# A change to a kernel

A Trainium2 kernel in raw Bass. Each change is traced through the code before it is run; then its result is given, and at the end why.

## The inputs

The reference program's inputs, by name, type and shape:

~~~text
x: float32 [4, 512, 1024]
ctx_4096: float32 [4, 64, 1024]
g_xattn: float32 [1]
g_ffn: float32 [1]
L0_xattn_Wq: float32 [1024, 4096]
L0_xattn_bq: float32 [4096]
L0_xattn_Wkv: float32 [1024, 2048]
L0_xattn_bkv: float32 [2048]
L0_xattn_Wo: float32 [4096, 1024]
L0_xattn_bo: float32 [1024]
L0_ffn_w12: float32 [2048, 1024]
L0_ffn_b12: float32 [2048]
L0_ffn_w3: float32 [1024, 1024]
L0_ffn_b3: float32 [1024]
~~~

## The kernel

This version passes the check below. Parts that the changes do not touch are left out, as marked.

~~~python
from contextlib import ExitStack
import numpy as np
import concourse.bass as bass
from concourse import mybir
F32 = mybir.dt.float32
F32R = mybir.dt.float32r
ALU = mybir.AluOpType
ACT = mybir.ActivationFunctionType
AX = mybir.AxisListType
P = 128
BATCH, SEQ, HID = 4, 512, 1024
KEYS = 64
HEADS, GROUPS, HDIM = 32, 8, 128
GH = HEADS // GROUPS
PASSES = 2
PB = BATCH // PASSES
PTOK = PB * SEQ
TILES = PTOK // P
BT = SEQ // P
MC = HID // P
FF = 1024
FC = FF // P
HK = GH * KEYS
KC = HK // P
PK = PB * KEYS
HALF = 512
KVJ = 2 * GROUPS
KV_RING = 4
EPS = 1e-5
SCALE = 1.0 / float(np.sqrt(HDIM))
W_KV = KVJ
W_LN = 2 * TILES
W_C, W_M, W_V = 2, GH * 2, PB * KC * 2
W_G = W_C + W_M + W_V
W_PASS = 2 * W_LN + GROUPS * W_G
W_HI_PASS = 2 * W_LN + GROUPS * (W_M + W_V)
G_BANKS = [4, 5] + [0, 1, 2, 3] * (W_M // 4) + [0, 1, 4, 5] * (W_V // 4)
LN2_BANKS = [0, 1, 2, 3] * (W_LN // 8) + [0, 1, 4, 5] * (W_LN // 8)
OPENING = ([("M", n) for n in range(4)] + [("C", n) for n in range(W_C)]
           + [item for t in range(4) for item in (("M", 4 + t), ("T", 2 * t), ("T", 2 * t + 1))])
FIRST = OPENING + [("T", n) for n in range(W_LN // 2, W_LN)] + [("V", n) for n in range(W_V)]
FIRST_BANKS = ([2, 3, 0, 1, 4, 5] + [2, 3, 0, 1] * ((len(OPENING) - 6) // 4)
# ... lines 43 to 48 stand in the diff
RES = 3
F2N = 2 * TILES
T_PASS = GROUPS * TILES + F2N
ST_PASS = GROUPS * TILES
def w_at(q, g, n):
    return q * W_PASS + g * W_G + (W_KV + n + W_LN)
def w_first(q, n):
    return q * W_PASS + (W_KV + n)
def w_ln2(q, n):
    return q * W_PASS + (W_KV + n + W_LN + GROUPS * W_G)
def hi_at(q, g, n):
    return q * W_HI_PASS + g * (W_M + W_V) + (n + W_LN)
def hi_first(q, n):
    return q * W_HI_PASS + sum(kind != "C" for kind, _ in FIRST[:n])
def hi_ln2(q, n):
    return q * W_HI_PASS + (n + W_LN + GROUPS * (W_M + W_V))
def freed(banks, n):
    same = [k for k in range(n) if banks[k] == banks[n]]
    return same[-1] + 1 if same else None
# ... lines 68 to 74 left out
def build(nc, x, ctx_t, g_xattn, g_ffn, wq_t, bq, wkv, bkv, wo, bo, w12, b12, w3, b3, ident_in, out):
    with ExitStack() as stack:
        sem = lambda name: stack.enter_context(nc.semaphore(name))
        bank = lambda name: stack.enter_context(nc.psum_tensor(name, [P, HALF], F32))
        KB = 1024
# ... lines 80 to 83 left out
        def at(name, shape, dt, offset=None):
            size = 4 * int(np.prod(shape[1:]))
            start = top[0] if offset is None else offset
            if offset is None:
                top[0] += -(-size // 32) * 32
            assert start + size <= SIZE, name
            return nc.alloc_sbuf_tensor_at(name, shape, dt, offset=base + start)
        xt_hi = at("xt_hi", [P, MC, PTOK], F32R)
        xt_lo = at("xt_lo", [P, MC, PTOK], F32R)
        work_at = top[0]
# ... lines 94 to 96 left out
        acc = at("acc", [P, TILES, HID], F32)
# ... lines 98 to 109 left out
        bkv_sb = at("bkv_sb", [P, KVJ], F32)
# ... lines 111 to 116 left out
        rstd = at("rstd", [P, TILES], F32)
        square_sum = at("square_sum", [P, TILES], F32)
        shift = at("shift", [P, TILES], F32)
        row_max = at("row_max", [P, 2, GH], F32)
        row_sum = at("row_sum", [P, 2, GH], F32)
        wkv_sb = at("wkv_sb", [P, KVJ, HID], F32, 0)
        wkv_hi = at("wkv_hi", [P, KV_RING, HID], F32R, work_at)
        wkv_lo = at("wkv_lo", [P, KV_RING, HID], F32R, work_at + 16 * KB)
# ... lines 125 to 131 stand in the diff
        w12_lo = at("w12_lo", [P, 2, MC, P], F32R, attn_at + 40 * KB)
        w12_raw = at("w12_raw", [P, 2, HID], F32, wo_at + 8 * KB)
        silu_sb = at("silu_sb", [P, 2, HALF], F32, tmp_at)
        hid_sb = at("hid_sb", [P, 2, HALF], F32, tmp_at + 4 * KB)
        w3_raw = at("w3_raw", [P, HALF], F32, tmp_at + 8 * KB)
        resid = at("resid", [P, RES, HALF], F32, tmp_at + 3 * KB)
        m_hi = work_hi[:, 0:MC * PB * HK].rearrange("p (c b k) -> p c b k", c=MC, b=PB)
        m_lo = work_lo[:, 0:MC * PB * HK].rearrange("p (c b k) -> p c b k", c=MC, b=PB)
        v_hi = work_hi[:, MC * PB * HK:].rearrange("p (b c n) -> p b c n", b=PB, c=KC)
        v_lo = work_lo[:, MC * PB * HK:].rearrange("p (b c n) -> p b c n", b=PB, c=KC)
# ... lines 142 to 145 left out
        x_norm = wo_sb
        ps_w = [bank("ps_w0"), bank("ps_w1")]
        ps_s = [bank("ps_s0"), bank("ps_s1")]
        ps_t = [bank("ps_t0"), bank("ps_t1")]
        wide = ps_w + ps_s + ps_t
        ps_o = [bank("ps_o0"), bank("ps_o1")]
        kv_dram = nc.dram_tensor("kv_scratch", (2, GROUPS, PASSES, P, PK), F32, kind="Internal").ap()
        x1_dram = nc.dram_tensor("x1_scratch", (BATCH * SEQ, HID), F32, kind="Internal").ap()
        kv_store = kv_dram.rearrange("k g q p m -> (k g) p q m")
        kv_load = kv_dram.rearrange("k g q p m -> (g q) p k m")
        x_tiles = x.rearrange("(q t p) n -> q t p n", q=PASSES, p=P)
        x1_tiles = x1_dram.rearrange("(q t p) n -> q t p n", q=PASSES, p=P)
        out_tiles = out.rearrange("(q t p) n -> q t p n", q=PASSES, p=P)
        wq_v = wq_t.rearrange("(g h p) n -> g p h n", g=GROUPS, p=P)
        wo_v = wo.rearrange("(g h p) n -> g p h n", g=GROUPS, p=P)
# ... lines 161 to 164 left out
        ctx_in = [sem("ctx_in0"), sem("ctx_in1")]
        ctx_hi_ready = sem("ctx_hi_ready")
        ctx_ready = sem("ctx_ready")
# ... lines 168 to 174 stand in the diff
        bias_added = sem("bias_added")
        x1_stored = sem("x1_stored")
        wq_in = sem("wq_in")
# ... lines 178 to 180 left out
        averaged = sem("averaged")
        squared = sem("squared")
        stats_ready = sem("stats_ready")
# ... lines 184 to 190 stand in the diff
        s_ready = sem("s_ready")
        s_free = sem("s_free")
        maxed = sem("maxed")
# ... lines 194 to 200 left out
        t_free = sem("t_free")
        o_ready = sem("o_ready")
        o_free = sem("o_free")
# ... lines 204 to 215 left out
        hid_ready = sem("hid_ready")
        hid_hi = sem("hid_hi")
        hid_lo = sem("hid_lo")
# ... lines 219 to 222 left out
        def alone(eng):
            eng.sem_inc(passed, 1)
# ... lines 225 to 227 left out
        def _(sp):
            half_ctx = MC // 2
            for s in range(KV_RING):
# ... lines 231 to 239 left out
            with sp.Fori(1, KVJ // KV_RING) as i:
                for s in range(KV_RING):
                    sp.wait_ge(wkv_hi_ready[s], i)
# ... lines 243 to 250 stand in the diff
                    alone(sp)
                    sp.dma_start(wo_sb[:, 2 * k:2 * k + 2, :], wo_v[0, :, 2 * k:2 * k + 2, :])\
                        .then_inc(wo_in[k], 16)
                with sp.Fori(1, GROUPS) as g:
                    sp.wait_ge(w_ready, w_at(q, g, -W_V))
                    sp.dma_start(wq_sb[:, :, :], wq_v[g]).then_inc(wq_in, 16)
                    sp.wait_ge(w_ready, w_at(q, g, 0))
                    sp.dma_start(kvg[:, :, :], kv_load[g * PASSES + q]).then_inc(kvg_in, 16)
# ... lines 259 to 265 left out
                sp.wait_ge(w_ready, w_at(q, GROUPS - 1, W_G))
# ... lines 267 to 280 left out
                sp.wait_ge(hid_lo, (q + 1) * (2 * FC) + CREDIT)
# ... lines 282 to 297 left out
        def _(pool):
            pool.sem_inc(half_over, LOADS)
            pool.sem_inc(pass_over, 1)
            for u in range(2):
                pool.sem_inc(w12_ready[u], 1)
            pool.sem_inc(w3_ready, 1)
            def split_wkv_lo(j, s):
                pool.wait_ge(wkv_hi_ready[s], j)
                alone(pool)
                nc.gpsimd.tensor_tensor(wkv_lo[:, s, :],
                                        wkv_sb[:, bass.ds((j - 1) * KV_RING + s, 1), :]
# ... lines 309 to 319 stand in the diff
                                        ALU.subtract).then_inc(wkv_ready[s], 1)
            with pool.Fori(0, KVJ // KV_RING - 1) as i:
                for s in range(KV_RING):
# ... lines 323 to 325 left out
            for s in range(KV_RING):
                store_kv(KVJ // KV_RING - 1, s)
            pool.wait_ge(tanh_ready, 1)
            def add_bias(q, which):
                pool.wait_ge(brow_in, q * 32 + (16 * which + 16))
                alone(pool)
                nc.gpsimd.tensor_scalar(bias_row[:, :], bias_row[:, :], tanh_g[:, which:which + 1], None,
# ... lines 333 to 339 stand in the diff
                        pool.wait_ge(bias_added, q * (2 * TILES) + (TILES + t + 1))
                        alone(pool)
                        pool.dma_start(x1_tiles[q, t], acc[:, t, :]).then_inc(x1_stored, 16)
# ... lines 343 to 351 left out
            with pool.Fori(0, PASSES) as q:
# ... lines 353 to 358 left out
                for n in range(F2N):
# ... lines 360 to 366 left out
                    pool.wait_ge(t_free, q * T_PASS + (ST_PASS + n + 1 + CREDIT))
                    alone(pool)
                    if TILES <= n < TILES + LOADS:
                        pool.sem_inc(half_over, 1)
# ... lines 371 to 375 left out
                pool.sem_inc(pass_over, 1)
        @block.tensor
        def _(pe):
            def three_pass(ps, w_hi_ap, w_lo_ap, m_hi_ap, m_lo_ap, first, last):
                pe.matmul(ps, w_hi_ap, m_hi_ap, start=first, stop=False)
                pe.matmul(ps, w_hi_ap, m_lo_ap, start=False, stop=False)
                return pe.matmul(ps, w_lo_ap, m_hi_ap, start=False, stop=last)
            pe.wait_ge(ctx_ready, 1)
            with pe.Fori(0, KVJ // KV_RING) as i:
                for s in range(KV_RING):
                    pe.wait_ge(wkv_ready[s], i + 1)
                    pe.wait_ge(w_free, i * KV_RING + (s + 1))
# ... lines 388 to 394 stand in the diff
            pe.wait_ge(consts_in, 48)
            def transposed(ps, which, n):
                t, half = divmod(n, 2)
                for k in range(4):
                    c = 4 * half + k
                    mm = pe.transpose(ps[:, k * P:(k + 1) * P],
# ... lines 401 to 409 stand in the diff
                    h = 2 * n + k
                    mm = pe.matmul(ps[:, k * PK:(k + 1) * PK], bqg[:, h:h + 1].to_broadcast([P, P]),
                                   kvg[:, 0, :], start=True, stop=True)
                mm.then_inc(w_ready, 1)
            def key_product(ps, n):
                h, c4 = divmod(n, 2)
                for k in range(4):
                    c = 4 * c4 + k
                    mm = pe.matmul(ps[:, k * PK:(k + 1) * PK], wq_sb[:, h, c * P:(c + 1) * P],
                                   kvg[:, 0, :], start=True, stop=True)
                mm.then_inc(w_ready, 1)
            def value_product(ps, n):
                k, b, half = n // (2 * PB), n // 2 % PB, n % 2
                for u in range(2):
                    mm = pe.matmul(ps[u * KEYS:(u + 1) * KEYS, :], kvg[:, 1, b * KEYS:(b + 1) * KEYS],
                                   wo_sb[:, 2 * k + u, half * HALF:(half + 1) * HALF],
                                   start=True, stop=True)
                mm.then_inc(w_ready, 1)
            def first_items(q, start, count):
                for pos in range(start, start + count):
# ... lines 430 to 442 stand in the diff
                    if kind == "T":
                        transposed(ps, 0, n)
                    else:
                        {"C": score_bias, "M": key_product, "V": value_product}[kind](ps, n)
# ... lines 447 to 455 stand in the diff
                    pe.wait_ge(t_free, q * T_PASS + g * TILES + CREDIT)
                return wide[G_BANKS[n]]
            def scores(q, g, t):
                b = t // BT
                tok = slice(t * P, (t + 1) * P)
                pe.wait_ge(s_free, q * ST_PASS + g * TILES + (t + 1))
                for c in range(MC):
                    mm = three_pass(ps_s[t % 2][:, 0:HK], xt_hi[:, c, tok], xt_lo[:, c, tok],
                                    m_hi[:, c, b, :], m_lo[:, c, b, :], c == 0, c == MC - 1)
                mm.then_inc(s_ready, 1)
            def transpose_probs(q, g, t):
                pe.wait_ge(probs_ready, q * ST_PASS + g * TILES + (t + 1))
                pe.wait_ge(t_free, q * T_PASS + g * TILES + (t + 1))
                for k in range(KC):
                    mm = pe.transpose(ps_t[t % 2][:, k * P:(k + 1) * P], probs[:, t % 3, k * P:(k + 1) * P],
                                      ident[:, :])
                mm.then_inc(t_ready, 1)
            def attend(q, g, t):
                b = t // BT
                pe.wait_ge(t_free, q * T_PASS + g * TILES + (t + 1 + CREDIT))
                for half in range(2):
                    cols = slice(half * HALF, (half + 1) * HALF)
                    pe.wait_ge(o_free, q * (2 * ST_PASS) + g * (2 * TILES) + (2 * t + half + 1))
                    for k in range(KC):
                        mm = three_pass(ps_o[half][:, :], pt_hi[:, t % 2, k, :], pt_lo[:, t % 2, k, :],
                                        v_hi[:, b, k, cols], v_lo[:, b, k, cols], k == 0, k == KC - 1)
                    mm.then_inc(o_ready, 1)
            def hidden(q, f, k, woven=None):
                tok = slice(k * HALF, (k + 1) * HALF)
                for u in range(2):
                    if k == 0:
                        pe.wait_ge(w12_ready[u], q * FC + (f + 2))
                    if woven and u == 1:
                        pe.wait_ge(o_free, (q + 1) * (2 * ST_PASS) + CREDIT)
                    pe.wait_ge((silu_ready, hid_ready)[u], q * (2 * FC) + f * 2 + (k + 1))
                    for c in range(MC):
                        mm = three_pass((ps_s, ps_o)[u][k][:, :], w12_hi[:, u, c, :], w12_lo[:, u, c, :],
                                        xt_hi[:, c, tok], xt_lo[:, c, tok], c == 0, c == MC - 1)
                        if c == MC - 1:
                            mm.then_inc((gate_ready, lin_ready)[u], 1)
                        if woven and (u, c) in woven:
                            transpose_tokens(q, woven[(u, c)])
            with pe.Fori(0, PASSES) as q:
                def step(g):
                    pe.wait_ge(kvg_in, q * (32 * GROUPS) + (g * 32 + 32))
                    for n in range(W_C):
                        score_bias(wide_bank(q, g, n), n)
                    pe.wait_ge(wq_in, q * (16 * GROUPS) + (g * 16 + 16))
                    for n in range(W_M):
                        key_product(wide_bank(q, g, W_C + n), n)
                    for n in range(W_V):
                        if n % (W_V // 2) == 0:
                            pe.wait_ge(wo_in[n // (W_V // 2)], q * (16 * GROUPS) + (g * 16 + 16))
                        value_product(wide_bank(q, g, W_C + W_M + n), n)
                def stream(g, first, last):
                    if first:
# ... lines 512 to 547 stand in the diff
                    hidden(q, f, 1)
                pe.wait_ge(w3_ready, (q + 1) * FC)
                pe.wait_ge(hid_lo, (q + 1) * (2 * FC) + (CREDIT - 2))
                for n in range(F2N):
# ... lines 552 to 555 left out
                    pe.wait_ge(t_free, q * T_PASS + (ST_PASS + n + 1))
                    tok = slice(t * P, (t + 1) * P)
                    w3_hi_half, w3_lo_half = ((w3a_hi, w3a_lo), (w3b_hi, w3b_lo))[half]
                    if n == 1:
                        pe.wait_ge(hid_lo, (q + 1) * (2 * FC) + CREDIT)
                    for f in range(FC):
                        if n == 0 and f == FC - 1:
                            pe.wait_ge(w3_ready, (q + 1) * FC + 1)
                            pe.wait_ge(hid_lo, (q + 1) * (2 * FC) + (CREDIT - 1))
                        mm = three_pass(ps_t[n % 2][:, :], h_hi[:, f, tok], h_lo[:, f, tok],
                                        w3_hi_half[:, f, :], w3_lo_half[:, f, :], f == 0, f == FC - 1)
                    mm.then_inc(t_ready, 1)
        @block.scalar
        def _(act):
            act.sem_inc(silu_ready, CREDIT)
# ... lines 571 to 578 left out
            def moments(q, t):
# ... lines 580 to 584 left out
                nc.scalar.activation(dump, acc[:, t, :], ACT.Copy, scale=1.0 / HID,
                                     accum_out=mean_var[:, t, 0:1]).then_inc(averaged, 1)
                act.wait_ge(averaged, i(1))
                nc.scalar.activation(dump, acc[:, t, :], ACT.Square, bias=mean_var[:, t, 0:1], scale=-1.0,
                                     accum_out=square_sum[:, t:t + 1]).then_inc(squared, 1)
            def root(q, i):
                act.wait_ge(var_ready, q * len(CHAINS) + (i + 1))
                nc.scalar.activation(rstd[:, CHAINS[i]], var_eps[:, CHAINS[i]], ACT.Sqrt).then_inc(std_ready, 1)
            def normalise_tokens(q, which, t):
                i = 0 if which == 0 else 1 + (t >= 4) + (t >= 6)
                act.wait_ge(ln_step, q * (len(CHAINS) * CHAIN_STEPS) + (i + 1) * CHAIN_STEPS)
                if t >= X_SLOTS[which]:
# ... lines 597 to 603 stand in the diff
                                     ps[:, :].rearrange("p (c n) -> p c n", c=4), ACT.Copy).then_inc(w_hi, 1)
            def key_product_hi(ps, n):
                h, c4 = divmod(n, 2)
                nc.scalar.activation(m_hi[:, 4 * c4:4 * c4 + 4, :, h * KEYS:(h + 1) * KEYS],
# ... lines 608 to 613 left out
            def first_items_hi(q, start, count):
                for pos in range(start, start + count):
                    kind, n = FIRST[pos]
                    if kind == "C":
                        continue
                    act.wait_ge(w_ready, w_first(q, pos + 1))
                    {"T": tokens_hi, "M": key_product_hi, "V": value_product_hi}[kind](wide[FIRST_BANKS[pos]], n)
            def split_tokens_hi(q, t):
                for n in (2 * t, 2 * t + 1):
                    act.wait_ge(w_ready, w_ln2(q, n + 1))
                    tokens_hi(wide[LN2_BANKS[n]], n)
# ... lines 625 to 628 left out
            def silu(q, f, k):
                act.wait_ge(gate_ready, q * (2 * FC) + (f * 2 + (k + 1)))
                alone(act)
                nc.scalar.activation(silu_sb[:, k, :], ps_s[k][:, :], ACT.Silu,
                                     bias=b12_sb[:, bass.ds(f, 1)]).then_inc(silu_ready, 1)
            def hidden_hi(q, f, k):
                act.wait_ge(hid_ready, q * (2 * FC) + (f * 2 + (k + 1 + CREDIT)))
# ... lines 636 to 651 left out
            with act.Fori(0, PASSES) as q:
                def step(g):
                    for n in range(W_M):
                        act.wait_ge(w_ready, w_at(q, g, W_C + n + 1))
                        key_product_hi(wide[G_BANKS[W_C + n]], n)
                    for n in range(W_V):
                        act.wait_ge(w_ready, w_at(q, g, W_C + W_M + n + 1))
                        value_product_hi(wide[G_BANKS[W_C + W_M + n]], n)
                def stream(g, first, last):
                    def exponentials(k):
                        act.wait_ge(shifted, q * ST_PASS + g * TILES + (k + 1))
                        nc.scalar.activation(probs[:, k % 3, :], probs[:, k % 3, :], ACT.Exp, scale=SCALE)\
                            .then_inc(exped, 1)
                    if first:
# ... lines 666 to 681 stand in the diff
                        exponentials(2)
                        first_items_hi(q, len(OPENING) + 8, W_V)
                    for k in range(TILES + 2):
# ... lines 685 to 689 left out
                        if k < TILES and not (first and k <= 2):
                            exponentials(k)
                        if last and k in (3, 4):
                            split_w12_hi(q, 0, k - 3)
                        if last and k == TILES - 1:
                            root(q, 1)
# ... lines 696 to 732 stand in the diff
                with act.Fori(0, FC - 1) as f:
                    hidden_chunk(q, f, True)
                hidden_chunk(q, FC - 1, False)
                act.wait_ge(hid_lo, (q + 1) * (2 * FC) + CREDIT)
                for n in range(FC):
                    act.wait_ge(w3b_in[n % 2], q * (16 * FC // 2) + (16 * (n // 2) + 16))
                    nc.scalar.activation(w3b_hi[:, n, :], w12_raw[:, n % 2, 0:HALF], ACT.Copy)\
# ... lines 740 to 746 stand in the diff
                alone(dve)
                nc.vector.tensor_copy(wkv_hi[:, s, :], raw).then_inc(wkv_hi_ready[s], 1)
                if s % 2:
                    dve.wait_ge(wkv_hi_ready[s], load)
# ... lines 751 to 757 stand in the diff
                part = slice(k * (MC // 2), (k + 1) * (MC // 2))
                dve.wait_ge(ctx_hi_ready, k + 1)
                nc.vector.tensor_tensor(ctx_lo[:, part, :], ctx_sb[:, part, :], ctx_hi[:, part, :].bitcast(F32),
                                        ALU.subtract).then_inc(ctx_ready, 1)
            for s in range(1, KV_RING):
                split_wkv(1, wkv_sb[:, s, :], s)
# ... lines 764 to 783 stand in the diff
                    last = nc.vector.bn_stats(stats[:, t, half, :], acc[:, t, half * HALF:(half + 1) * HALF])
                return last
            def variances(q, i):
                tiles = CHAINS[i]
                if i == 0:
                    dve.wait_ge(squared, q * TILES + TILES)
                    nc.vector.tensor_scalar(var_eps[:, tiles], square_sum[:, tiles], 1.0 / HID, EPS,
                                            ALU.mult, ALU.add).then_inc(var_ready, 1)
                    return
                at_stat = q * (2 * (len(CHAINS) - 1)) + (2 * (i - 1))
                dve.wait_ge(stats_ready, at_stat + 1)
                alone(dve)
                for t in range(TILES)[tiles]:
                    last = nc.vector.bn_aggr(mean_var[:, t, :], stats[:, t, :, :].rearrange("p a b -> p (a b)"))
                last.then_inc(stats_ready, 1)
# ... lines 799 to 801 left out
            def inverse_roots(q, i):
                at_step = lambda k: q * (len(CHAINS) * CHAIN_STEPS) + (i * CHAIN_STEPS + k)
                tiles = CHAINS[i]
                r, v, w = rstd[:, tiles], var_eps[:, tiles], shift[:, tiles]
                dve.wait_ge(std_ready, q * len(CHAINS) + (i + 1))
                nc.vector.reciprocal(r, r).then_inc(ln_step, 1)
                dve.wait_ge(ln_step, at_step(1))
                nc.vector.tensor_tensor(w, r, r, ALU.mult).then_inc(ln_step, 1)
                dve.wait_ge(ln_step, at_step(2))
                nc.vector.scalar_tensor_tensor(out=w, in0=w, scalar=-0.5, in1=v,
                                               op0=ALU.mult, op1=ALU.mult).then_inc(ln_step, 1)
                dve.wait_ge(ln_step, at_step(3))
                nc.vector.scalar_tensor_tensor(out=r, in0=w, scalar=1.5, in1=r,
                                               op0=ALU.add, op1=ALU.mult).then_inc(ln_step, 1)
# ... lines 816 to 821 stand in the diff
                nc.vector.tensor_tensor(xt_lo[cols], ps[:, :].rearrange("p (c n) -> p c n", c=4),
                                        xt_hi[cols].bitcast(F32), ALU.subtract).then_inc(w_free, 1)
            def key_product_lo(ps, n):
                h, c4 = divmod(n, 2)
                cols = (slice(None), slice(4 * c4, 4 * c4 + 4), slice(None), slice(h * KEYS, (h + 1) * KEYS))
                nc.vector.tensor_tensor(m_lo[cols], ps[:, :].rearrange("p (c b k) -> p c b k", c=4, b=PB),
                                        m_hi[cols].bitcast(F32), ALU.subtract).then_inc(w_free, 1)
            def value_product_lo(ps, n):
                k, b, half = n // (2 * PB), n // 2 % PB, n % 2
                cols = (slice(None), b, k, slice(half * HALF, (half + 1) * HALF))
                nc.vector.tensor_tensor(v_lo[cols], ps[:, :], v_hi[cols].bitcast(F32), ALU.subtract)\
                    .then_inc(w_free, 1)
            def take_bias(ps, n):
                nc.vector.tensor_copy(sbias[:, :, 2 * n:2 * n + 2, :],
                                      ps[:, 0:2 * PK].rearrange("p (h b m) -> p b h m", h=2, b=PB))\
                    .then_inc(w_free, 1)
            def first_items_lo(q, start, count):
                for pos in range(start, start + count):
                    kind, n = FIRST[pos]
                    if kind == "C":
                        dve.wait_ge(w_ready, w_first(q, pos + 1))
                    else:
                        dve.wait_ge(w_hi, hi_first(q, pos + 1))
                    {"C": take_bias, "T": tokens_lo, "M": key_product_lo, "V": value_product_lo}[kind](
                        wide[FIRST_BANKS[pos]], n)
            def split_tokens_lo(q, t):
                for n in (2 * t, 2 * t + 1):
                    dve.wait_ge(w_hi, hi_ln2(q, n + 1))
                    tokens_lo(wide[LN2_BANKS[n]], n)
            def biased_scores(q, g, t):
# ... lines 852 to 855 left out
                nc.vector.tensor_tensor(tile, ps_s[t % 2][:, 0:HK].rearrange("p (h m) -> p h m", h=GH),
                                        sbias[:, b, :, :], ALU.add).then_inc(s_free, 1)
                dve.wait_ge(s_free, i(1 + CREDIT))
# ... lines 859 to 862 left out
            def normalise(q, g, t):
# ... lines 864 to 866 left out
                nc.vector.tensor_reduce(row_sum[:, t % 2, :], tile, AX.X, ALU.add).then_inc(summed, 1)
# ... lines 868 to 870 left out
                nc.vector.tensor_tensor(tile, tile, row_sum[:, t % 2, :].unsqueeze(2).to_broadcast([P, GH, KEYS]),
                                        ALU.mult).then_inc(probs_ready, 1)
            dve.wait_ge(tanh_ready, 1)
            with dve.Fori(0, PASSES) as q:
                def step(g):
                    for n in range(W_C):
                        dve.wait_ge(w_ready, w_at(q, g, n + 1))
                        take_bias(wide[G_BANKS[n]], n)
                    for n in range(W_M):
                        dve.wait_ge(w_hi, hi_at(q, g, n + 1))
                        key_product_lo(wide[G_BANKS[W_C + n]], n)
                    for n in range(W_V):
                        dve.wait_ge(w_hi, hi_at(q, g, W_M + n + 1))
                        value_product_lo(wide[G_BANKS[W_C + W_M + n]], n)
                def stream(g, first, last):
                    if first:
# ... lines 887 to 893 stand in the diff
                            biased_scores(q, g, k)
                        if 0 <= k - 1 < TILES:
                            normalise(q, g, k - 1)
                        if first and k < 2:
                            first_items_lo(q, len(OPENING) + 4 * k, 4)
                        if first and k == 2:
# ... lines 900 to 907 stand in the diff
                            nc.vector.tensor_tensor(pt_lo[:, t % 2, :, :].rearrange("p c n -> p (c n)"),
                                                    ps_t[t % 2][:, 0:HK],
# ... lines 910 to 919 stand in the diff
                                dve.wait_ge(bias_added, q * (2 * TILES) + (t + 1))
                            for half in range(2):
                                cols = slice(half * HALF, (half + 1) * HALF)
                                dve.wait_ge(o_ready, q * (2 * ST_PASS) + g * (2 * TILES) + (2 * t + half + 1))
                                nc.vector.scalar_tensor_tensor(out=acc[:, t, cols], in0=ps_o[half][:, :],
                                                               scalar=tanh_g[:, 0:1], in1=acc[:, t, cols],
                                                               op0=ALU.mult, op1=ALU.add).then_inc(o_free, 1)
                            if last:
                                dve.wait_ge(o_free, q * (2 * ST_PASS) + g * (2 * TILES) + (2 * t + 2 + CREDIT))
                                done = token_stats(t)
                                for i in range(1, len(CHAINS)):
                                    if t == CHAINS[i].stop - 1:
# ... lines 932 to 938 stand in the diff
                    split_tokens_lo(q, t)
                def hidden_chunk(f, split_next):
# ... lines 941 to 945 left out
                    for k in range(2):
                        tok = slice(k * HALF, (k + 1) * HALF)
                        i = lambda n: q * (2 * FC) + (f * 2 + (k + n))
                        dve.wait_ge(silu_ready, i(1 + CREDIT))
                        dve.wait_ge(lin_ready, i(1))
                        dve.wait_ge(hid_lo, i(1))
                        nc.vector.scalar_tensor_tensor(out=hid_sb[:, k, :], in0=ps_o[k][:, :],
                                                       scalar=b12_sb[:, bass.ds(f + FC, 1)], in1=silu_sb[:, k, :],
                                                       op0=ALU.add, op1=ALU.mult).then_inc(hid_ready, 1)
# ... lines 955 to 957 left out
                        nc.vector.tensor_tensor(h_lo[:, bass.ds(f, 1), tok].rearrange("p c n -> p (c n)"),
                                                hid_sb[:, k, :],
                                                h_hi[:, bass.ds(f, 1), tok].rearrange("p c n -> p (c n)").bitcast(F32),
                                                ALU.subtract).then_inc(hid_lo, 1)
# ... lines 962 to 966 left out
                for n in range(F2N):
# ... lines 968 to 970 left out
                    nc.vector.scalar_tensor_tensor(out=resid[:, s, :], in0=ps_t[n % 2][:, :],
                                                   scalar=tanh_g[:, 1:2], in1=resid[:, s, :],
                                                   op0=ALU.mult, op1=ALU.add).then_inc(t_free, 1)
# ... lines 974 to 1007 left out
~~~

## The check

Each version is built for the chip and then run in the instruction-level simulator with its race detector on. The run must end, and the outputs must be finite and agree with the reference within bounds. A version can fail by a data race, a semaphore race, a deadlock, NaN or inf, wrong values, a read of memory that it has not written, or a refusal by the build. The simulator fills memory that was never written with NaN and refuses most reads of bytes that still belong to an earlier tile.

## Change 1, to the kernel above

~~~diff
--- before.py
+++ after.py
@@ -43,6 +43,7 @@
                + [4, 5, 0, 1] * ((len(FIRST) - len(OPENING)) // 4))
 X_SLOTS = (4, 2)
 CREDIT = 2
+W_CREDIT = 4
 CHAINS = (slice(0, TILES), slice(0, 4), slice(4, 6), slice(6, TILES))
 CHAIN_STEPS = 5
 LOADS = 5
@@ -125,7 +126,7 @@
         ctx_hi = at("ctx_hi", [P, MC, BATCH * KEYS], F32R, work_at + 32 * KB)
         ctx_sb = at("ctx_sb", [P, MC, BATCH * KEYS], F32, work_at + 40 * KB)
         ctx_lo = at("ctx_lo", [P, MC, BATCH * KEYS], F32R, work_at + 40 * KB)
-        kv_out = at("kv_out", [P, 2, BATCH * KEYS], F32, work_at + 48 * KB)
+        kv_out = at("kv_out", [P, KV_RING, BATCH * KEYS], F32, work_at + 48 * KB)
         w3a_hi = at("w3a_hi", [P, FC, HALF], F32R, attn_at)
         w3a_lo = at("w3a_lo", [P, FC, HALF], F32R, attn_at + 16 * KB)
         w12_hi = at("w12_hi", [P, 2, MC, P], F32R, attn_at + 32 * KB)
@@ -168,7 +169,7 @@
         wkv_hi_ready = [sem(f"wkv_hi_ready{s}") for s in range(KV_RING)]
         wkv_ready = [sem(f"wkv_ready{s}") for s in range(KV_RING)]
         wkv_in = [sem(f"wkv_in{s}") for s in range(4)]
-        kv_stored = [sem(f"kv_stored{s}") for s in range(2)]
+        kv_stored = [sem(f"kv_stored{s}") for s in range(KV_RING)]
         x_in = [sem(f"x_in{t}") for t in range(TILES)]
         brow_in = sem("brow_in")
         brow_ready = sem("brow_ready")
@@ -184,7 +185,7 @@
         var_ready = sem("var_ready")
         ln_step = sem("ln_step")
         std_ready = sem("std_ready")
-        norm_ready = sem("norm_ready")
+        norm_ready = [sem("norm_ready0"), sem("norm_ready1")]
         w_ready = sem("w_ready")
         w_hi = sem("w_hi")
         w_free = sem("w_free")
@@ -243,8 +244,8 @@
                     alone(sp)
                     sp.dma_start(wkv_sb[:, bass.ds(i * KV_RING + s, 1), :].rearrange("p c n -> p (c n)"),
                                  wkv[i * KV_RING + s]).then_inc(wkv_in[s], 16)
-            for s in range(2):
-                sp.wait_ge(kv_stored[s], 16 * KVJ // 2)
+            for s in range(KV_RING):
+                sp.wait_ge(kv_stored[s], 16 * KVJ // KV_RING)
             with sp.Fori(0, PASSES) as q:
                 for k in range(2):
                     sp.wait_ge(w_ready, w_first(q, FIRST.index(("T", 2 * (5 + 2 * k) + 1)) + 1))
@@ -309,11 +310,11 @@
                                         .rearrange("p c n -> p (c n)"),
                                         wkv_hi[:, s, :].bitcast(F32), ALU.subtract).then_inc(wkv_ready[s], 1)
             def store_kv(i, s):
-                pool.wait_ge(w_free, i * KV_RING + (s + 1 + CREDIT))
+                pool.wait_ge(w_free, i * KV_RING + (s + 1 + W_CREDIT))
                 alone(pool)
                 pool.dma_start(kv_store[i * KV_RING + s],
-                               kv_out[:, s % 2, :].rearrange("p (q m) -> p q m", q=PASSES))\
-                    .then_inc(kv_stored[s % 2], 16)
+                               kv_out[:, s, :].rearrange("p (q m) -> p q m", q=PASSES))\
+                    .then_inc(kv_stored[s], 16)
             for s in range(0, KV_RING, 2):
                 nc.gpsimd.wait_ge(wkv_hi_ready[s], 1)
                 nc.gpsimd.tensor_tensor(wkv_lo[:, s, :], wkv_sb[:, s, :], wkv_hi[:, s, :].bitcast(F32),
@@ -333,7 +334,7 @@
                                         ALU.mult).then_inc(brow_ready, 1)
                 pool.wait_ge(brow_ready, q * 2 + (which + 1))
                 for t in range(TILES):
-                    pool.wait_ge(norm_ready, q * (2 * TILES) + (which * TILES + t + 1))
+                    pool.wait_ge(norm_ready[t % 2], q * TILES + (which * TILES // 2 + t // 2 + 1))
                     nc.gpsimd.tensor_tensor(acc[:, t, :], acc[:, t, :], bias_row[:, :], ALU.add)\
                         .then_inc(bias_added, 1)
                     if which == 1:
@@ -388,7 +389,7 @@
                     for c in range(MC):
                         if s == 0 and c == MC // 2:
                             pe.wait_ge(ctx_ready, 2)
-                        mm = three_pass(ps_w[s % 2][:, 0:BATCH * KEYS],
+                        mm = three_pass(wide[s][:, 0:BATCH * KEYS],
                                         wkv_hi[:, s, c * P:(c + 1) * P], wkv_lo[:, s, c * P:(c + 1) * P],
                                         ctx_hi[:, c, :], ctx_lo[:, c, :], c == 0, c == MC - 1)
                     mm.then_inc(w_ready, 1)
@@ -401,9 +402,9 @@
                                       x_norm[:, t % X_SLOTS[which], c * P:(c + 1) * P], ident[:, :])
                 mm.then_inc(w_ready, 1)
             def transpose_tokens(q, t):
-                pe.wait_ge(norm_ready, q * (2 * TILES) + (TILES + t + 1))
+                pe.wait_ge(norm_ready[t % 2], q * TILES + (TILES // 2 + t // 2 + 1))
                 for n in (2 * t, 2 * t + 1):
-                    pe.wait_ge(w_free, w_ln2(q, CREDIT + (freed(LN2_BANKS, n) or 0)))
+                    pe.wait_ge(w_free, w_ln2(q, W_CREDIT + (freed(LN2_BANKS, n) or 0)))
                     transposed(wide[LN2_BANKS[n]], 1, n)
             def score_bias(ps, n):
                 for k in range(2):
@@ -430,13 +431,13 @@
                     kind, n = FIRST[pos]
                     before = freed(FIRST_BANKS, pos)
                     if kind == "T" and n % 2 == 0:
-                        pe.wait_ge(norm_ready, q * (2 * TILES) + (n // 2 + 1))
+                        pe.wait_ge(norm_ready[n // 2 % 2], q * TILES + (n // 4 + 1))
                     if kind == "V" and n % (W_V // 2) == 0:
                         pe.wait_ge(wo_in[n // (W_V // 2)], q * (16 * GROUPS) + 16)
                     if before is not None:
-                        pe.wait_ge(w_free, w_first(q, CREDIT + before))
+                        pe.wait_ge(w_free, w_first(q, W_CREDIT + before))
                     elif FIRST_BANKS[pos] in (0, 1):
-                        pe.wait_ge(w_free, w_first(q, CREDIT))
+                        pe.wait_ge(w_free, w_first(q, W_CREDIT))
                     elif FIRST_BANKS[pos] in (4, 5):
                         pe.wait_ge(t_free, q * T_PASS + CREDIT)
                     ps = wide[FIRST_BANKS[pos]]
@@ -447,9 +448,9 @@
             def wide_bank(q, g, n):
                 before = freed(G_BANKS, n)
                 if before is not None:
-                    pe.wait_ge(w_free, w_at(q, g, CREDIT + before))
+                    pe.wait_ge(w_free, w_at(q, g, W_CREDIT + before))
                 elif G_BANKS[n] in (0, 1):
-                    pe.wait_ge(w_free, w_at(q, g, CREDIT))
+                    pe.wait_ge(w_free, w_at(q, g, W_CREDIT))
                 elif G_BANKS[n] in (2, 3):
                     pe.wait_ge(s_free, q * ST_PASS + g * TILES + CREDIT)
                 else:
@@ -512,36 +513,36 @@
                         pe.wait_ge(kvg_in, q * (32 * GROUPS) + 32)
                         pe.wait_ge(wq_in, q * (16 * GROUPS) + 16)
                         first_items(q, 0, len(OPENING))
-                        pe.wait_ge(w_free, w_first(q, FIRST.index(("M", W_M - 1)) + 1 + CREDIT))
+                        pe.wait_ge(w_free, w_first(q, FIRST.index(("M", W_M - 1)) + 1 + W_CREDIT))
                     else:
-                        pe.wait_ge(w_free, w_at(q, g, W_C + W_M + CREDIT))
+                        pe.wait_ge(w_free, w_at(q, g, W_C + W_M + W_CREDIT))
                     for k in range(TILES + 3):
                         if k < TILES:
                             if first:
-                                pe.wait_ge(w_free, w_first(q, FIRST.index(("T", 2 * k + 1)) + 1 + CREDIT))
+                                pe.wait_ge(w_free, w_first(q, FIRST.index(("T", 2 * k + 1)) + 1 + W_CREDIT))
                             scores(q, g, k)
                         if first and k < 2:
                             first_items(q, len(OPENING) + 4 * k, 4)
                         if first and k == 2:
                             first_items(q, len(OPENING) + 8, W_V)
                         if k == 2:
-                            pe.wait_ge(w_free, w_first(q, len(FIRST) + CREDIT) if first
-                                       else w_at(q, g, W_G + CREDIT))
-                        if last and k == TILES + 1:
-                            transpose_tokens(q, 0)
+                            pe.wait_ge(w_free, w_first(q, len(FIRST) + W_CREDIT) if first
+                                       else w_at(q, g, W_G + W_CREDIT))
                         if 0 <= k - 2 < TILES:
                             transpose_probs(q, g, k - 2)
                         if last and k == TILES + 1:
-                            transpose_tokens(q, 1)
+                            transpose_tokens(q, 0)
                         if last and k == TILES + 2:
                             transpose_tokens(q, 2)
                             transpose_tokens(q, 3)
                         if k >= 3:
                             attend(q, g, k - 3)
+                        if last and k == TILES + 1:
+                            transpose_tokens(q, 1)
                 groups(pe, step, stream)
-                pe.wait_ge(w_free, w_ln2(q, W_LN // 2 + CREDIT))
-                hidden(q, 0, 0, {(0, MC - 1): 4, (1, 1): 5, (1, 3): 6, (1, 5): 7})
-                pe.wait_ge(w_free, w_ln2(q, W_LN + CREDIT))
+                pe.wait_ge(w_free, w_ln2(q, W_LN // 2 + W_CREDIT))
+                hidden(q, 0, 0, {(0, 3): 4, (0, 7): 5, (1, 2): 6, (1, 5): 7})
+                pe.wait_ge(w_free, w_ln2(q, W_LN + W_CREDIT))
                 hidden(q, 0, 1)
                 with pe.Fori(1, FC) as f:
                     hidden(q, f, 0)
@@ -597,7 +598,7 @@
                     n = 2 * (t - X_SLOTS[which]) + 1
                     act.wait_ge(w_ready, w_ln2(q, n + 1) if which else w_first(q, FIRST.index(("T", n)) + 1))
                 nc.scalar.activation(x_norm[:, t % X_SLOTS[which], :], acc[:, t, :], ACT.Identity,
-                                     bias=shift[:, t:t + 1], scale=rstd[:, t:t + 1]).then_inc(norm_ready, 1)
+                                     bias=shift[:, t:t + 1], scale=rstd[:, t:t + 1]).then_inc(norm_ready[t % 2], 1)
             def tokens_hi(ps, n):
                 t, half = divmod(n, 2)
                 nc.scalar.activation(xt_hi[:, 4 * half:4 * half + 4, t * P:(t + 1) * P],
@@ -666,16 +667,14 @@
                         root(q, 0)
                         first_items_hi(q, 0, 4)
                         normalise_tokens(q, 0, 0)
-                        for t in range(4):
-                            first_items_hi(q, 6 + 3 * t, 1)
-                            normalise_tokens(q, 0, t + 1)
-                            first_items_hi(q, 7 + 3 * t, 2)
-                        normalise_tokens(q, 0, 5)
-                        first_items_hi(q, len(OPENING), 2)
+                        first_items_hi(q, 6, 3)
+                        normalise_tokens(q, 0, 2)
+                        first_items_hi(q, 9, 6)
+                        normalise_tokens(q, 0, 4)
+                        first_items_hi(q, 15, 3)
                         normalise_tokens(q, 0, 6)
-                        first_items_hi(q, len(OPENING) + 2, 2)
+                        first_items_hi(q, len(OPENING), 4)
                         exponentials(0)
-                        normalise_tokens(q, 0, 7)
                         first_items_hi(q, len(OPENING) + 4, 2)
                         exponentials(1)
                         first_items_hi(q, len(OPENING) + 6, 2)
@@ -696,37 +695,37 @@
                         if last and k == TILES:
                             normalise_tokens(q, 1, 0)
                             normalise_tokens(q, 1, 1)
-                            split_tokens_hi(q, 0)
                 for t in range(TILES):
                     act.wait_ge(half_over, q * LOADS + (t // 2 + 1))
                     alone(act)
-                    act.wait_ge(w_ready, 3 * t // 2 + 2)
+                    act.wait_ge(w_ready, 5 * t // 4 + 2)
                     act.dma_start(acc[:, t, :], x_tiles[q, t]).then_inc(x_in[t], 16)
                     if t >= 3:
                         moments(q, t - 3)
                 act.wait_ge(half_over, q * LOADS + LOADS)
                 alone(act)
-                act.wait_ge(w_ready, KVJ - 3)
+                act.wait_ge(w_ready, KVJ - 4)
                 act.dma_start(wq_sb[:, :, :], wq_v[0]).then_inc(wq_in, 16)
                 act.dma_start(bias_row[:, :], bo).then_inc(brow_in, 16)
                 act.dma_start(bqg[:, :], bq[0]).then_inc(kvg_in, 16)
-                act.wait_ge(kv_stored[0], 16 * (GROUPS // 2 + 1))
+                act.wait_ge(kv_stored[0], 16 * (GROUPS // KV_RING + 1))
                 act.dma_start(kvg[:, :, :], kv_load[q]).then_inc(kvg_in, 16)
                 for t in range(TILES - 3, TILES):
                     moments(q, t)
                 groups(act, step, stream)
+                split_tokens_hi(q, 0)
                 normalise_tokens(q, 1, 2)
                 split_tokens_hi(q, 1)
                 normalise_tokens(q, 1, 3)
+                root(q, 2)
                 split_tokens_hi(q, 2)
+                normalise_tokens(q, 1, 4)
                 split_tokens_hi(q, 3)
-                root(q, 2)
-                normalise_tokens(q, 1, 4)
                 normalise_tokens(q, 1, 5)
                 split_tokens_hi(q, 4)
                 root(q, 3)
+                split_tokens_hi(q, 5)
                 normalise_tokens(q, 1, 6)
-                split_tokens_hi(q, 5)
                 normalise_tokens(q, 1, 7)
                 split_tokens_hi(q, 6)
                 split_tokens_hi(q, 7)
@@ -740,7 +739,8 @@
                         .then_inc(w3b_hi_ready[n % 2], 1)
         @block.vector
         def _(dve):
-            for s in (w_free, s_free, t_free, o_free, hid_ready, hid_lo):
+            dve.sem_inc(w_free, W_CREDIT)
+            for s in (s_free, t_free, o_free, hid_ready, hid_lo):
                 dve.sem_inc(s, CREDIT)
             def split_wkv(load, raw, s):
                 dve.wait_ge(wkv_in[s], load * 16)
@@ -751,7 +751,7 @@
                     nc.vector.tensor_tensor(wkv_lo[:, s, :], raw, wkv_hi[:, s, :].bitcast(F32), ALU.subtract)\
                         .then_inc(wkv_ready[s], 1)
             def evacuate_kv(j, s):
-                nc.vector.tensor_scalar(kv_out[:, s % 2, :], ps_w[s % 2][:, 0:BATCH * KEYS],
+                nc.vector.tensor_scalar(kv_out[:, s, :], wide[s][:, 0:BATCH * KEYS],
                                         bkv_sb[:, bass.ds(j, 1)], None, ALU.add).then_inc(w_free, 1)
             split_wkv(1, wkv_sb[:, 0, :], 0)
             for k in range(2):
@@ -764,20 +764,18 @@
             dve.wait_ge(consts_in, 48)
             for s in range(KV_RING):
                 dve.wait_ge(w_ready, s + 1)
-                if s >= 2:
-                    dve.wait_ge(kv_stored[s % 2], 16)
                 evacuate_kv(s, s)
                 split_wkv(2, wkv_sb[:, KV_RING + s, :], s)
             with dve.Fori(1, KVJ // KV_RING - 1) as i:
                 for s in range(KV_RING):
                     dve.wait_ge(w_ready, i * KV_RING + (s + 1))
-                    dve.wait_ge(kv_stored[s % 2], i * (16 * KV_RING // 2) + 16 * (s // 2))
+                    dve.wait_ge(kv_stored[s], i * 16)
                     evacuate_kv(i * KV_RING + s, s)
                     split_wkv(i + 2, wkv_sb[:, bass.ds((i + 1) * KV_RING + s, 1), :]
                               .rearrange("p c n -> p (c n)"), s)
             for s in range(KV_RING):
                 dve.wait_ge(w_ready, KVJ - KV_RING + (s + 1))
-                dve.wait_ge(kv_stored[s % 2], 16 * ((KVJ - KV_RING + s) // 2))
+                dve.wait_ge(kv_stored[s], 16 * (KVJ // KV_RING - 1))
                 evacuate_kv(KVJ - KV_RING + s, s)
             def token_stats(t):
                 for half in range(2):
@@ -816,6 +814,12 @@
                 dve.wait_ge(ln_step, at_step(4))
                 nc.vector.scalar_tensor_tensor(out=w, in0=mean_var[:, tiles, 0], scalar=-1.0,
                                                in1=r, op0=ALU.mult, op1=ALU.mult).then_inc(ln_step, 1)
+            def normalise_odd_tokens(q, t):
+                dve.wait_ge(ln_step, q * (len(CHAINS) * CHAIN_STEPS) + CHAIN_STEPS)
+                if t >= X_SLOTS[0]:
+                    dve.wait_ge(w_ready, w_first(q, FIRST.index(("T", 2 * (t - X_SLOTS[0]) + 1)) + 1))
+                nc.vector.tensor_scalar(x_norm[:, t % X_SLOTS[0], :], acc[:, t, :], rstd[:, t:t + 1],
+                                        shift[:, t:t + 1], ALU.mult, ALU.add).then_inc(norm_ready[1], 1)
             def tokens_lo(ps, n):
                 t, half = divmod(n, 2)
                 cols = (slice(None), slice(4 * half, 4 * half + 4), slice(t * P, (t + 1) * P))
@@ -887,7 +891,13 @@
                         variances(q, 0)
                         first_items_lo(q, 0, 2)
                         inverse_roots(q, 0)
-                        first_items_lo(q, 2, len(OPENING) - 2)
+                        normalise_odd_tokens(q, 1)
+                        first_items_lo(q, 2, 7)
+                        normalise_odd_tokens(q, 3)
+                        first_items_lo(q, 9, 6)
+                        normalise_odd_tokens(q, 5)
+                        first_items_lo(q, 15, 3)
+                        normalise_odd_tokens(q, 7)
                         dve.wait_ge(pass_over, q + 1)
                     for k in range(TILES + 3):
                         if k < TILES:
@@ -900,8 +910,6 @@
                             first_items_lo(q, len(OPENING) + 8, W_V)
                         if last and k == TILES:
                             inverse_roots(q, 1)
-                        if last and k == TILES + 1:
-                            split_tokens_lo(q, 0)
                         if 0 <= k - 2 < TILES:
                             t = k - 2
                             dve.wait_ge(pt_hi_ready, q * ST_PASS + g * TILES + (t + 1))
@@ -910,10 +918,12 @@
                                                     pt_hi[:, t % 2, :, :].rearrange("p c n -> p (c n)").bitcast(F32),
                                                     ALU.subtract).then_inc(t_free, 1)
                         if last and k == TILES + 1:
+                            split_tokens_lo(q, 0)
+                        if last and k == TILES + 2:
                             split_tokens_lo(q, 1)
-                        if last and k == TILES + 2:
                             split_tokens_lo(q, 2)
                             split_tokens_lo(q, 3)
+                            inverse_roots(q, 2)
                         if k >= 3:
                             t = k - 3
                             if first:
@@ -932,7 +942,6 @@
                                         done.then_inc(stats_ready, 1)
                                         variances(q, i)
                 groups(dve, step, stream)
-                inverse_roots(q, 2)
                 split_tokens_lo(q, 4)
                 inverse_roots(q, 3)
                 for t in range(5, TILES):
~~~

### Trace

1. The hunks, in order.
- `W_CREDIT = 4` is added.
- `kv_out` grows from 2 to 4 slots (4 KiB at `work_at + 48 * KB`), and `kv_stored` becomes four semaphores.
- `norm_ready` becomes a pair, indexed by `t % 2`.
- SP waits for four `kv_stored`. `store_kv` uses slot `s` and `W_CREDIT`. The pool's bias wait uses the pair.
- PE's KV products go to `wide[s]`, banks 0 to 3, instead of `ps_w[s % 2]`.
- All PE waits on `w_free` use `W_CREDIT`.
- PE's second-norm transposes move, and so does the weave in `hidden`.
- ACT normalises even tokens only in the first norm. Its load thresholds change, and `root(q, 2)`, `normalise_tokens(q, 1, 4)` and some splits move.
- DVE adds 4 to `w_free`, evacuates `wide[s]`, gains `normalise_odd_tokens`, moves its splits, and moves `inverse_roots(q, 2)` into the stream.

2. `kv_out` space. m and v each take 8·2·256 = 2·2·1024 = 4096 floats, so the `work_lo` views span 32 KiB. If `work_lo` follows `work_hi` at `work_at + 32 KB`, `kv_out` lies at 48 to 52 KiB, inside `v_lo`. Is `v_lo` written before the stores finish? Value products wait for `wo_in`, whose loads SP issues only after `sp.wait_ge(kv_stored[s], 16 * KVJ // KV_RING)` = 64 for all four. Each slot stores four times, 4·16 = 64. Closed.

3. KV slot reuse. For item n = 4i+s, DVE's first trip needs no store wait. At i = 1 it waits for 16, at i = 2 for 32, and in the tail for 48. Each is the full count of all earlier stores from that slot, so one store per semaphore is in flight. `store_kv` waits `w_free >= n + 1 + 4`, exactly evacuation n. Closed.

4. KV bank reuse. PE waits `w_free >= i * KV_RING + (s + 1)`. With a start value of 4, n = 4 needs 5, which is evacuation 0, the last user of bank 0. n = 15 needs 16, which is evacuation 11. Within the loop the ring is sound. After it, PE holds order only through evacuation 11. Items 12, 13, 14 and 15 sit in banks 0, 1, 2 and 3.

5. The first kvg load. K of group 0 is j = 0 and V is j = 8, both s = 0. Store 8 is the third on `kv_stored[0]`, so 16·(8//4+1) = 48 is right. This orders the load after evacuation 8 only.

6. Handover from KV to `FIRST`. `FIRST_BANKS` begins 2, 3, 0, 1, 4, 5, so position 0 ("M", 0) writes bank 2 and position 1 ("M", 1) bank 3. Does anything hold them until DVE has read items 14 and 15? In `first_items`, `before` is None for both. The branch `elif FIRST_BANKS[pos] in (0, 1)` does not take banks 2 and 3, and neither does `(4, 5)`. No wait is made at the item.
The waits in front are `consts_in` 48, `kvg_in` 32 and `wq_in` 16. `wq_in` rests on `act.wait_ge(w_ready, KVJ - 4)` = 12, a PE count. `kvg_in` rests on store 8. Neither implies evacuation 14, which DVE does after `w_ready >= 15` and `kv_stored[2] >= 48`.
Position 2 (bank 0) waits `w_free >= w_first(0, 4)` = 16+4 = 20, all sixteen evacuations, but it comes after both unguarded writes. Before the change banks 2 and 3 had no KV user, so no wait was needed.

7. What this amounts to. `key_product` writes `ps[:, k * PK:(k + 1) * PK]`, all 512 columns of bank 2. `evacuate_kv` reads columns 0:256 of `wide[2]`. The bytes overlap, on two engines, with no semaphore path from read to write. PE's order covers only its own matmuls. The Trainium skill's PSUM page says two engines in one bank and quadrant at once raise a collision, and asks for a semaphore guard by bank. This is a data race on bank 2, and again on bank 3 with item 15.

8. First norm. ACT does tiles 0, 2, 4, 6 and DVE 1, 3, 5, 7. DVE does tile 3 after position 8, while PE needs it at position 16 (T6). Tile 5 reuses slot 1 after T3, and tile 7 slot 3 after T7, each by the `w_ready` wait. The pair counts four per norm, eight per pass, which matches `q * TILES + which * TILES // 2 + t // 2 + 1`. Operands are [P, 1] scalars in SBUF. Closed.

9. Second-norm order, ACT against DVE. ACT now runs `root(q, 2)`, `split_tokens_hi(q, 2)`, `normalise_tokens(q, 1, 4)`, `split_tokens_hi(q, 3)`. For t = 4, i = 2, and the wait is `ln_step >= 20q + 15`. The third five come from `inverse_roots(q, 2)`.
DVE at k = 10 runs `split_tokens_lo` 1, 2, 3 and then `inverse_roots(q, 2)`. `split_tokens_lo(q, 3)` starts with `w_hi >= hi_ln2(q, 7)`, whose increment comes from `split_tokens_hi(q, 3)`. ACT has supplied six of the second norm's conversions and stands in front of the seventh. ACT waits for DVE and DVE for ACT, so this is a cycle at the end of pass 0's attention, if the run gets that far.

10. Banks in the second norm. Tile 1 uses banks 2 and 3 after `transpose_probs(7)`, whose `probs_ready` follows DVE's read of the last scores. Tile 5 uses banks 4 and 5 after `attend(7)` has waited for `t_free`. Both close.

11. Weighing. Two faults stand. The cycle in step 9 is certain but lies at the end of pass 0's attention. The unguarded writes of banks 2 and 3 come at its very first products, much earlier, and a detector that follows semaphore order sees them whatever the timing. The forecast is a data race between DVE's evacuation of KV item 14 and PE's first key product. A hang is the alternative if the race goes unreported.

Verdict before the run: it fails with a data race (chance of passing: 2 in 100).

### Result

The version failed with a data race.

~~~text
PsumBankConflict: PSUM bank conflict (core 0): PE WRITE(ps_s0) and the earlier DVE READ(ps_s0) both use PSUM bank 2, partitions 0-31, and nothing orders them: the earlier instruction is DVE instruction #41 and engine PE is only synchronized with DVE instructions through #38.
Prior Instruction I-4663 : DVE TensorScalarPtr wait:S[kv_stored2]>=48 out=[dt.float32@kv_out_82_set+512:[[1024, 128], [1, 256]]] in=[dt.float32@ps_s0_set:[[512, 128], [1, 256]], dt.float32@bkv_sb_64_set+14:[[16, 128], [1, 1]]] op0=AluOpType.add reverse0=False op1=AluOpType.bypass reverse1=False apply_transpose=False is_tensor_scalar_addr=False is_scalar_tensor_tensor=False is_tensor_tensor_scan=False negate_second_output=False  update:S[w_free]++1
Current Instruction I-1038 :  PE Matmult wait:S[wq_in]>=R[PE_tmp_1035] out=[dt.float32@ps_s0_set:[[512, 128], [1, 128]]] in=[dt.float32@kvg_56_set:[[256, 128], [1, 128]], dt.float32@wq_sb_54_set:[[4096, 128], [1, 128]]] start_tensor_calc=True stop_tensor_calc=True tile_size=(128, 128) tile_position=(0, 0) 
~~~

## Trying a fix

Step 6: `bkv_sb+14` marks item 14's evacuation, DVE #41, still reading bank 2 when `("M", 0)` writes it; PE knows DVE only through #38. Bank 3 shares the slip; one `w_free` wait guards both. Step 9's `split_tokens_lo(q, 3)` and `inverse_roots(q, 2)` cycle is mended too.

~~~diff
--- before.py
+++ after.py
@@ -437,5 +437,5 @@
                     if before is not None:
                         pe.wait_ge(w_free, w_first(q, W_CREDIT + before))
-                    elif FIRST_BANKS[pos] in (0, 1):
+                    elif FIRST_BANKS[pos] in (0, 1, 2, 3):
                         pe.wait_ge(w_free, w_first(q, W_CREDIT))
                     elif FIRST_BANKS[pos] in (4, 5):
@@ -923,6 +923,6 @@
                             split_tokens_lo(q, 1)
                             split_tokens_lo(q, 2)
+                            inverse_roots(q, 2)
                             split_tokens_lo(q, 3)
-                            inverse_roots(q, 2)
                         if k >= 3:
                             t = k - 3
~~~

Position 0 now waits for `w_free` 20 in pass 0, the start value plus sixteen evacuations, none of which needs a first product. The swap lets DVE finish `ln_step` 15 before it needs the seventh conversion; `root(q, 2)` precedes `split_tokens_hi(q, 2)`, so its input comes. No space changes. The remaining risk is an overlap in left-out lines or in the earlier load thresholds that the first race hid. Chance of passing: 88 in 100.

The patched version passed the check.

The pass bears out both edits together; neither was run alone, and the patched version was not run on a chip. The wait cures the race. The message says that nothing orders item 14's read before the write; it does not say, as the try does, that the read was still going on. At position 0 its 20 also covers evacuation 15, one more than bank 2 needs (19 would do), which gives up that small overlap; position 1 needs the 20. The swap cures the cycle. The four-bank ring and the split first norm stay.

## Why change 1 failed

The deciding rule comes from the message, and the Trainium skill's PSUM page agrees: guard PSUM by bank and quadrant. Before the change the KV ring used only banks 0 and 1, which `elif FIRST_BANKS[pos] in (0, 1)` covered.

By that page a chip reports an error and may return wrong data if the accesses meet in time, and an early matmul would also overwrite item 14. Whether the timing brings this about is not run.

The second fault's rule: two engines that each wait for what the other does later never go on, so a producer's step must stand before the wait that depends on it.

The trace in hindsight. The forecast was right. Step 6 decided it, and step 7 names the pair of accesses. Step 2 rests on the left-out placement of `work_lo`. Step 1's "All PE waits on `w_free` use `W_CREDIT`" is too wide: the KV ring's own wait, quoted in step 4, names no credit. The forecast does not rest on it.

Step 9's cycle is a second fault that the failing run did not reach. The failing version's hang is not run, but the printed lines close the cycle. The patched version does not have it, since `inverse_roots(q, 2)` now precedes `split_tokens_lo(q, 3)`.

To carry over. When a ring is widened onto PSUM banks that it did not use before, check that the next phase's first write to each added bank is ordered after the ring's last read of it, at the write or through an earlier wait; where nothing else gives that order, a guard that lists banks by number must be extended with the ring.
